# A change to a kernel

A Trainium2 kernel in raw Bass. Each change is traced through the code before it is run; then its result is given, and at the end why.

## The inputs

From the reference program:

~~~python
kernel_name = 'mk_prb_d1_jaxref_r8_b42707'
_drawn_inputs = setup_inputs
def setup_inputs(seed: int=0):
    np.random.seed(seed)
    _w = jnp.asarray
    def _L0_attn_setup():
        import jax, jax.numpy as jnp
        import numpy as np
        B, T, D, R = (4, 256, 128, 32)
        key = jax.random.key(seed)
        kx, ku = jax.random.split(key)
        x = jax.random.normal(kx, (B, T, D), dtype=jnp.float32)
        U = jax.random.normal(ku, (D, R), dtype=jnp.float32) * 0.05
        return {'x': x, 'U': U}
    _L0_attn_in = _L0_attn_setup()
    def _L0_ffn_setup():
        import jax, jax.numpy as jnp
        import numpy as np
        B, S, H = (4, 256, 128)
        E, K = (8, 2)
        I_R, I_S = (4 * H, 8 * H)
        CAP_FACTOR = 1.25
        SCALE = 1.0
        key = jax.random.key(seed)
        ks = jax.random.split(key, 9)
        std = 0.02
        return {'x': jax.random.normal(ks[0], (B, S, H), jnp.float32), 'router_w': std * jax.random.normal(ks[1], (E, H), jnp.float32), 'rg': std * jax.random.normal(ks[2], (E, H, I_R), jnp.float32), 'ru': std * jax.random.normal(ks[3], (E, H, I_R), jnp.float32), 'rd': std * jax.random.normal(ks[4], (E, I_R, H), jnp.float32), 'sg': std * jax.random.normal(ks[5], (H, I_S), jnp.float32), 'su': std * jax.random.normal(ks[6], (H, I_S), jnp.float32), 'sd': std * jax.random.normal(ks[7], (I_S, H), jnp.float32)}
    _L0_ffn_in = _L0_ffn_setup()
    _d = {'L0_attn_x': _L0_attn_in['x'], 'L0_attn_U': _L0_attn_in['U'], 'L0_ffn_router_w': _L0_ffn_in['router_w'], 'L0_ffn_rg': _L0_ffn_in['rg'], 'L0_ffn_ru': _L0_ffn_in['ru'], 'L0_ffn_rd': _L0_ffn_in['rd'], 'L0_ffn_sg': _L0_ffn_in['sg'], 'L0_ffn_su': _L0_ffn_in['su'], 'L0_ffn_sd': _L0_ffn_in['sd']}
    _x0 = _d['L0_attn_x']
    _d['L0_attn_x'] = jax.random.normal(jax.random.fold_in(jax.random.key(seed), 1), (4, 512, 128), dtype=_x0.dtype)
    del _x0
    return _d
def setup_inputs(seed=0):
    import zlib
    import numpy as np
    out = dict(_drawn_inputs(seed))
    spreads = {}
    factors = {'L0_attn_U': 8.0,
     'L0_ffn_router_w': 8.0,
     'L0_ffn_rg': 8.0,
     'L0_ffn_ru': 8.0,
     'L0_ffn_rd': 8.0,
     'L0_ffn_sg': 6.802,
     'L0_ffn_su': 6.762,
     'L0_ffn_sd': 6.765}
    for name, (base, spread) in spreads.items():
        noise = np.random.default_rng([zlib.crc32(name.encode()), seed]).standard_normal(out[name].shape)
        drawn = base * np.exp(spread * noise) if base else spread * noise
        out[name] = jnp.asarray(drawn.astype(out[name].dtype))
    for name, factor in factors.items():
        out[name] = (out[name] * factor).astype(out[name].dtype)
    return out
~~~

## The kernel

This version passes the check below. Parts that the changes do not touch are left out, as marked.

~~~python
from contextlib import ExitStack
import concourse.bass as bass
from concourse import mybir
ALU = mybir.AluOpType
ACT = mybir.ActivationFunctionType
AX_X = mybir.AxisListType.X
F32 = mybir.dt.float32
F32R = mybir.dt.float32r
BF16 = mybir.dt.bfloat16
I32 = mybir.dt.int32
P = 128
LN_EPS = 1e-5
# ... lines 13 to 15 left out
def moe_attention_kernel(nc, x_in, U_in, rw_in, rg_in, ru_in, rd_in, sg_in, su_in, sd_in, out):
    B, S, D = x_in.shape
    R = U_in.shape[1]
    E, _, IR = rg_in.shape
    IS = sg_in.shape[1]
    assert D == P and S == 512 and R == 32 and TOP_K == 2
    T = B * S
    NT = T // P
    TG = S // P
# ... lines 25 to 37 left out
    ON_DVE = [TG // 2] + [TG - 1] * (B - 1)
    WIDE = range(1, EARLY)
    NR = slice(3 * R, 3 * R + 4)
# ... lines 41 to 47 left out
    at = {chunk: q for q, chunk in enumerate(ORDER)}
# ... lines 49 to 68 left out
    def width(q):
        return S if ORDER[q][0] == "block" else CAP
# ... lines 71 to 79 left out
    with ExitStack() as ctx:
        def sb(name, shape, dt=F32):
            return ctx.enter_context(nc.sbuf_tensor(name, shape, dt))
        def sem(name):
            return ctx.enter_context(nc.semaphore(name))
# ... lines 85 to 92 left out
        fill = sb("fill", [P, RW])
        minus_ones = sb("minus_ones", [P, P])
        tri = sb("tri", [P, P], BF16)
        ones_bf = sb("ones_bf", [P, P], BF16)
        ones_f = sb("ones_f", [P, P])
        e_ids = sb("e_ids", [P, E])
        e_ids_i = sb("e_ids_i", [P, E], I32)
        from_lo = sb("from_lo", [P, 1])
        minus_lo = sb("minus_lo", [P, 1])
        first_two = sb("first_two", [P, 1])
        last_two = sb("last_two", [P, 1])
        seg = sb("seg", [P, E * NT])
        place_i = sb("place_i", [P, NT], I32)
        place = sb("place", [P, 2, NT])
        later = sb("later", [P, NT])
# ... lines 108 to 114 stand in the diff
        U_raw = sb("U_raw", [P, R])
        U_hi = sb("U_hi", [P, 3, R], F32R)
        U_lo = sb("U_lo", [P, 3, R], F32R)
        yL = sb("yL", [P, T], F32R)
        yR = sb("yR", [P, T], F32R)
        rden = sb("rden", [P, NT])
        stats = sb("stats", [P, NT, 6])
        mv = sb("mv", [P, NT, 2])
        ve = sb("ve", [P, 2, NT])
        root = sb("root", [P, 2, NT])
        nw_a = sb("nw_a", [P, 2, NT])
        nw_b = sb("nw_b", [P, 2, NT])
        nw_c = sb("nw_c", [P, 2, NT])
        rstd = sb("rstd", [P, 2, NT])
        nmr = sb("nmr", [P, NT])
# ... lines 130 to 163 left out
        def down_weights_of(e):
            s = e % RD
            if s < 2:
                return rd_hi[:, s, :, :], rd_lo[:, s, :, :]
            return rd_more[:, s - 2, 0, :, :], rd_more[:, s - 2, 1, :, :]
        xg = sb("xg", [P, XB, 3, RW])
        xgT_hi = sb("xgT_hi", [P, 2, CAP], F32R)
        xgT_lo = sb("xgT_lo", [P, 2, CAP], F32R)
        silu = sb("silu", [P, 2, S])
        hid_s = sb("hid_s", [P, CS, S])
        hid_hi = sb("hid_hi", [P, PARTS, S], F32R)
        hid_lo = sb("hid_lo", [P, PARTS, S], F32R)
        assert CS == 2 * TG and B % 2 == 0
        assert CS * D + 2 * CR * D <= T
        sd_hi, sd_lo = [t[:, 0:CS * D].rearrange("p (c d) -> p c d", c=CS) for t in (yL, yR)]
# ... lines 179 to 190 stand in the diff
        with ExitStack() as room:
            routed = room.enter_context(nc.sbuf_tensor("routed", [P, 2, NT, D], F32))
        bank = [ctx.enter_context(nc.psum_tensor(f"bank{i}", [P, 512], F32)) for i in range(8)]
        gate_b = [bank[0], bank[2], bank[4]]
        up_b = [bank[1], bank[3], bank[5]]
        up_ring = [bank[1], bank[3], bank[4]]
# ... lines 197 to 202 stand in the diff
            return gate_b[bank_set(q)]
        def up_bank(q):
            return up_b[bank_set(q)] if q < FIRST else up_ring[(q - FIRST) % 3]
        rw_ps = turn_b[1][:, 2 * P:2 * P + E]
        assert 4 * E == P // B
        lg_ps = bank[5][:, 0:NT * E]
        rank_cols = slice(NT * 2 * E, NT * 3 * E)
        rank_ps = bank[5][:, rank_cols].rearrange("p (e t) -> p e t", e=E)
        tot_ps = bank[5][:, NT * 3 * E:NT * 4 * E]
        x_in_s = [sem(f"x_loaded{g}") for g in range(B)]
        rw_loaded, U_loaded = sem("rw_loaded"), sem("U_loaded")
        sw_loaded = [sem(f"sw_loaded{h}") for h in range(3)]
        sd_loaded = sem("sd_loaded")
        ew_loaded = [sem(f"ew_loaded{i}") for i in range(2)]
        rd_loaded = [sem(f"rd_loaded{i}") for i in range(2)]
# ... lines 218 to 220 left out
        scattered = sem("scattered")
# ... lines 222 to 228 left out
        fill_set, fill_zeroed = sem("fill_set"), sem("fill_zeroed")
        ones_set = sem("ones_set")
        wgt_ready = sem("wgt_ready")
        dve_const = sem("dve_const")
        dve_step = sem("dve_step")
        ve_ready = sem("ve_ready")
        root_ready = sem("root_ready")
        rstd_ready, nmr_ready = sem("rstd_ready"), sem("nmr_ready")
        xn_ready = sem("xn_ready")
        xn_ready_act = sem("xn_ready_act")
        rwT_zeroed = sem("rwT_zeroed")
        rwT_turned, rwT_hi_s, rwT_ready = sem("rwT_turned"), sem("rwT_hi_s"), sem("rwT_ready")
        U_hi_s, U_ready = sem("U_hi_s"), sem("U_ready")
        xnT_turned, xnT_hi_s, xnT_ready = sem("xnT_turned"), sem("xnT_hi_s"), sem("xnT_ready")
# ... lines 243 to 248 stand in the diff
        pos_ready = sem("pos_ready")
        slots_ready = sem("slots_ready")
        places_ready = sem("places_ready")
        score_done, prob_ready = sem("score_done"), sem("prob_ready")
        att_done, att_added = sem("att_done"), sem("att_added")
        sw_hi_s, sw_ready, sw_ready_dve = sem("sw_hi_s"), sem("sw_ready"), sem("sw_ready_dve")
        ew_hi_s, ew_split_dve, ew_split_pool = sem("ew_hi_s"), sem("ew_split_dve"), sem("ew_split_pool")
        rd_hi_s, rd_split_dve, rd_split_pool = sem("rd_hi_s"), sem("rd_split_dve"), sem("rd_split_pool")
        xg_turned, xg_hi_s, xg_ready = sem("xg_turned"), sem("xg_hi_s"), sem("xg_ready")
        gate_done, chunk_done = sem("gate_done"), sem("chunk_done")
        silu_ready, hid_ready = sem("silu_ready"), sem("hid_ready")
        first_down, end_down, turned = sem("first_down"), sem("end_down"), sem("turned")
        sd_hi_s, sd_split = sem("sd_hi_s"), sem("sd_split")
        hid_hi_s, hid_split, parts_used = sem("hid_hi_s"), sem("hid_split"), sem("parts_used")
# ... lines 263 to 275 left out
        block = ctx.enter_context(nc.Block())
        @block.sync
        def _(sp):
# ... lines 279 to 290 left out
            def load_x(g):
                sp.dma_start(acc[:, TG * g:TG * g + TG, :], x_v[g]).then_inc(x_in_s[g], 16)
            def load_shared(h, first, last):
                cols = slice(2 * P * first, 2 * P * last)
                sp.dma_start(sw_raw[:, 0, cols], sg_in[:, cols]).then_inc(sw_loaded[h], 16)
                sp.dma_start(sw_raw[:, 1, cols], su_in[:, cols]).then_inc(sw_loaded[h], 16)
# ... lines 297 to 332 left out
            def load_routed(k):
                for g in range(B):
                    sp.dma_start(routed[:, k, TG * g:TG * g + TG, :].rearrange("p t d -> p (t d)"), routed_v[k, g]
# ... lines 336 to 359 left out
            for g in range(B - 1):
                sp.wait_ge(summed, B + g + 1)
                sp.dma_start(out_v[g], acc[:, TG * g:TG * g + TG, :]).then_inc(out_written, 16)
            for h in range(2):
                sp.wait_ge(block_added, B + h)
                sp.dma_start(out_v[B - 1][:, 2 * h:2 * h + 2, :],
                             acc[:, TG * (B - 1) + 2 * h:TG * (B - 1) + 2 * h + 2, :]).then_inc(out_written, 16)
            sp.wait_ge(out_written, 16 * (B + 1))
        @block.gpsimd
        def _(pool):
# ... lines 370 to 374 left out
            G = nc.gpsimd
            G.iota(fill[:, 1:2].bitcast(I32), pattern=[[0, 1]], base=2 * T, channel_multiplier=0
                   ).then_inc(fill_set, 1)
            G.memset(minus_ones[:, :], -1.0)
            after(G.memset(ones_f[:, :], 1.0))
            G.affine_select(out=ident[:, :], in_=ones_f[:, :], compare_op=ALU.is_equal,
                            fill=0.0, base=0, pattern=[[-1, P]], channel_multiplier=1)
            G.affine_select(out=tri[:, :], in_=minus_ones[:, :], compare_op=ALU.is_ge,
                            fill=0.0, base=0, pattern=[[-1, P]], channel_multiplier=1)
            G.iota(place_i[:, :], pattern=[[1, NT]], base=0, channel_multiplier=NT)
            G.iota(slot0_i[:, :, :], pattern=[[CAP, E], [0, NT]], base=0, channel_multiplier=0)
            G.iota(e_ids_i[:, :], pattern=[[1, E]], base=0, channel_multiplier=0).then_inc(ids_set, 1)
            K0 = 3 * R
            G.affine_select(out=first_two[:, :], in_=ones_f[:, 0:1], compare_op=ALU.is_ge,
                            fill=0.0, base=K0 + 1, pattern=[[0, 1]], channel_multiplier=-1)
            G.affine_select(out=last_two[:, :], in_=ones_f[:, 0:1], compare_op=ALU.is_ge,
                            fill=0.0, base=-(K0 + 2), pattern=[[0, 1]], channel_multiplier=1)
            after(G.affine_select(out=from_lo[:, :], in_=minus_ones[:, 0:1], compare_op=ALU.is_ge,
                                  fill=0.0, base=-(K0 + 1), pattern=[[0, 1]], channel_multiplier=1))
            G.affine_select(out=minus_lo[:, :], in_=from_lo[:, :], compare_op=ALU.is_ge,
                            fill=0.0, base=K0 + 2, pattern=[[0, 1]], channel_multiplier=-1)
            G.affine_select(out=seg[:, :].rearrange("p (e t) -> p e t", e=E),
# ... lines 397 to 399 left out
            pool.wait_ge(consts, 1)
            G.memset(xg[TAIL:P, :, 2, :], 0.0).then_inc(xg_padded, 1)
            pool.wait_ge(xg_padded, 1)
            def split_shared(i):
                cols = slice(2 * P * i, 2 * P * (i + 1))
                pool.wait_ge(sw_hi_s, i + 1)
                G.tensor_tensor(sw_lo[:, :, cols], sw_raw[:, :, cols], sw_hi[:, :, cols].bitcast(F32),
                                ALU.subtract).then_inc(sw_ready, 1)
            split_shared(0)
            split_shared(1)
            pool.wait_ge(xnT_turned, 2)
            pool.wait_ge(U_hi_s, 1)
            for j in range(3):
                last = G.tensor_tensor(U_lo[:, j, :], U_raw[:, :], U_hi[:, j, :].bitcast(F32), ALU.subtract)
# ... lines 414 to 419 stand in the diff
            pool.wait_ge(row2_copied, 16)
            pool.wait_ge(wgt_ready, 1)
            pool.wait_ge(places_ready, 1)
            pool.wait_ge(slots_ready, 1)
            for t in range(NT):
                for k, row in enumerate((row1, row2)):
                    G.indirect_dma_start(
                        slots_dram, bass.IndirectOffsetOnAxis(slot_i[:, k, t:t + 1], 0), row[:, t, 0:RW], None,
                        bounds_check=E * CAP - 1, oob_is_err=False).then_inc(scattered, 16)
            def split_weights(e):
                pool.wait_ge(ew_hi_s, 2 * (e + 1))
                hi, lo = weights_of(e)
                G.tensor_tensor(lo, ew_raw[:, e % 2, :, :], hi.bitcast(F32), ALU.subtract).then_inc(ew_split_pool, 1)
            def split_down_weights(e):
                pool.wait_ge(rd_hi_s, e + 1)
                hi, lo = down_weights_of(e)
                G.tensor_tensor(lo, rd_raw[:, e % 2, :, :], hi.bitcast(F32), ALU.subtract).then_inc(rd_split_pool, 1)
            def write_routed(e):
                pool.wait_ge(eo_ready, e + 1)
                for r in range(3):
                    n = P if r < 2 else TAIL
                    G.indirect_dma_start(
# ... lines 442 to 452 left out
        def _(act):
            C = nc.scalar
            def root_of(gs):
                ts = slice(TG * gs[0], TG * (gs[-1] + 1))
                act.wait_ge(ve_ready, pass_of[gs[0]] + 1)
                C.activation(root[:, :, ts], ve[:, :, ts], ACT.Sqrt, scale=0.25).then_inc(root_ready, 1)
            def normalize(g):
                act.wait_ge(nmr_ready, pass_of[g] + 1)
                for t in range(TG * g + ON_DVE[g], TG * g + TG):
                    last = C.activation(xn[:, t, :], acc[:, t, :], ACT.Identity, bias=nmr[:, t:t + 1],
                                        scale=rstd[:, 0, t:t + 1])
                last.then_inc(xn_ready_act, 1)
            def turned_hi(g):
                act.wait_ge(xnT_turned, g + 1)
                C.copy(xnT_hi[:, S * g:S * g + S], turn_b[g % 2][:, :]).then_inc(xnT_hi_s, 1)
            def y_hi(g):
                cols = slice(S * g, S * g + S)
# ... lines 470 to 484 stand in the diff
                             bias=first_two[NR, 0:1], scale=last_two[NR, 0:1]).then_inc(yL_ready, 1)
            def exps(b):
                for j in range(TG):
                    t = TG * b + j
                    act.wait_ge(score_done, t + 1)
                    if j == 0 and b >= 2:
                        act.wait_ge(att_done, 2 * (b - 1))
                    C.activation(probs[:, b % 2, j, :], bank[j][:, :], ACT.Exp, scale=2.0
                                 ).then_inc(prob_ready, 1)
            def silu_chunk(q):
                act.wait_ge(gate_done, q + 1)
                if q >= 2:
                    act.wait_ge(hid_ready, q - 1)
                n = width(q)
                C.activation(silu[:, q % 2, 0:n], gate_bank(q)[:, 0:n], ACT.Silu).then_inc(silu_ready, 1)
            def split_hi(q):
# ... lines 501 to 504 left out
                C.copy(hid_hi[:, w % PARTS, 0:n], up_bank(q)[:, 0:n]).then_inc(hid_hi_s, 1)
            def copy_out(job):
# ... lines 507 to 509 left out
                C.copy(turned_out[:, 0:width(q)], sums_b[:, 0:width(q)]).then_inc(out_copied, 1)
            def round_weights(e, w):
                if w == 0:
# ... lines 513 to 515 left out
                    elif e >= 3:
                        act.wait_ge(att_done, 2 * B)
                C.copy(weights_of(e)[0][:, w, :], ew_raw[:, e % 2, w, :]).then_inc(ew_hi_s, 1)
            def round_down_weights(e):
# ... lines 520 to 522 left out
                elif e >= 2:
                    act.wait_ge(y_ready, B)
                    act.wait_ge(lg_done, 1)
                C.copy(down_weights_of(e)[0], rd_raw[:, e % 2, :, :]).then_inc(rd_hi_s, 1)
            def slots_hi(e):
# ... lines 528 to 530 left out
                C.copy(xgT_hi[:, e % 2, :], turn_b[0][:, 0:CAP]).then_inc(xg_hi_s, 1)
            def round_shared(i):
                cols = slice(2 * P * i, 2 * P * (i + 1))
                act.wait_ge(sw_loaded[min(i, 2)], 32)
                C.copy(sw_hi[:, :, cols], sw_raw[:, :, cols]).then_inc(sw_hi_s, 1)
# ... lines 536 to 541 left out
            C.copy(rwT[:, B - 1, 0:E], rw_ps).then_inc(rwT_hi_s, 1)
            round_shared(1)
            act.wait_ge(U_loaded, 16)
            for j in range(3):
                last = C.copy(U_hi[:, j, :], U_raw[:, :])
            last.then_inc(U_hi_s, 1)
            root_of(PASSES[1])
            silu_chunk(0)
            round_shared(2)
            normalize(1)
            silu_chunk(1)
            normalize(2)
            turned_hi(1)
            normalize(3)
            turned_hi(2)
            silu_chunk(2)
            turned_hi(3)
            round_shared(3)
            silu_chunk(3)
            silu_chunk(4)
            act.wait_ge(lgT_done, B)
            C.copy(lgT[:, :], bank[4][:, :]).then_inc(lgT_copied, 1)
# ... lines 564 to 590 stand in the diff
                if job_after(q) is not None:
                    copy_out(job_after(q))
                silu_chunk(q)
                if q == CLOSE:
                    copy_out(len(JOBS) - 1)
                if q - 1 in nth_split:
                    split_hi(q - 1)
                if kind == "block" and i == WIDE[0]:
                    if c == 0:
                        round_down_weights(0)
                    elif c in (1, 2):
                        round_weights(1, c - 1)
                    elif c == 3:
                        round_down_weights(1)
                    elif c in (4, 5):
                        round_weights(2, c - 4)
                    elif c == 6:
                        round_down_weights(2)
                elif kind == "block" and i == EARLY - 1:
                    if c < 2:
                        round_weights(3, c)
                    elif c == 2:
                        round_down_weights(3)
                    elif c in (3, 4):
                        round_weights(4, c - 3)
                    elif c == 6:
                        slots_hi(0)
                elif kind == "expert":
                    if c == 1 and i + 1 < E:
                        slots_hi(i + 1)
                    if c in (0, 1) and i >= 1 and i + EW - 1 < E:
                        round_weights(i + EW - 1, c)
                    if c == 3 and i >= 1 and i + RD - 1 < E:
                        round_down_weights(i + RD - 1)
        @block.vector
        def _(dve):
            steps = [0]
            V = nc.vector
            def mark(ins):
                steps[0] += 1
                ins.then_inc(dve_step, 1)
            def settle():
                dve.wait_ge(dve_step, steps[0])
            def then(ins):
                mark(ins)
# ... lines 636 to 642 stand in the diff
            dve.wait_ge(ids_set, 1)
            V.tensor_copy(e_ids[:, :], e_ids_i[:, :])
            V.tensor_copy(place[:, 0, :], place_i[:, :])
            then(V.tensor_copy(slot0[:, :, :], slot0_i[:, :, :]))
            V.tensor_scalar(place[:, 1, :], place[:, 0, :], float(T), None, ALU.add)
            V.tensor_scalar(slot_end[:, :, :], slot0[:, :, :], float(CAP), None, ALU.add)
            by_row = ident[:, :].rearrange("p (g i e) -> p g i e", g=B, e=E)
            V.tensor_tensor(fold[:, :, :], by_row[:, :, 0, :], by_row[:, :, 1, :], ALU.add
                            ).then_inc(dve_const, 1)
            def stats_of(g):
                dve.wait_ge(x_in_s[g], 16)
                for t in range(TG * g, TG * g + TG):
                    last = V.bn_stats(stats[:, t, :], acc[:, t, :])
                mark(last)
            def variances_of(gs):
                settle()
                ts = slice(TG * gs[0], TG * (gs[-1] + 1))
# ... lines 660 to 665 left out
            def rstd_of(gs):
                ts = slice(TG * gs[0], TG * (gs[-1] + 1))
# ... lines 668 to 677 left out
            def normalize(g):
                for t in range(TG * g, TG * g + ON_DVE[g]):
                    last = V.tensor_scalar(xn[:, t, :], acc[:, t, :], mv[:, t, 0:1], rstd[:, 0, t:t + 1],
                                           ALU.subtract, ALU.mult)
                last.then_inc(xn_ready, 1)
            def turned_lo(g):
                cols = slice(S * g, S * g + S)
                dve.wait_ge(xnT_hi_s, g + 1)
                V.tensor_tensor(xnT_lo[:, cols], turn_b[g % 2][:, :], xnT_hi[:, cols].bitcast(F32),
                                ALU.subtract).then_inc(xnT_ready, 1)
# ... lines 688 to 690 left out
            def route_logits():
                dve.wait_ge(lg_done, 1)
                then(V.tensor_tensor(z[:, :, :].rearrange("p (g j) e -> p j g e", g=B),
                                     lg_ps.rearrange("p (j g e) -> p j g e", j=TG, g=B),
                                     rms[:, :].rearrange("p (g j o) -> p j g o", g=B, o=1
                                                         ).to_broadcast([P, TG, B, E]), ALU.mult))
                mark(V.tensor_reduce(m1[:, :], z[:, :, :], AX_X, ALU.max))
            def route_best():
                settle()
                then(V.tensor_tensor(z2[:, :, :], z[:, :, :], per_token(m1[:, :]), ALU.subtract))
# ... lines 701 to 730 left out
            def route_slots():
# ... lines 732 to 734 left out
                V.tensor_tensor(pos[:, :, :], incl[:, :, :], rank_ps, ALU.add).then_inc(pos_ready, 1)
                dve.wait_ge(pos_ready, 1)
                then(V.tensor_tensor(over[:, :, :], pos[:, :, :], slot_end[:, :, :], ALU.is_ge))
                then(V.scalar_tensor_tensor(out=flat(slot[:, :, :]), in0=flat(over[:, :, :]),
                                            scalar=float(2 * NO_SLOT), in1=flat(pos[:, :, :]),
                                            op0=ALU.mult, op1=ALU.add))
                for k in range(2):
                    last = V.tensor_tensor(pick[:, k, :, :], chosen[:, k, :, :],
                                           slot[:, :, :].rearrange("p e t -> p t e"), ALU.mult)
                then(last)
                then(V.tensor_reduce(slot_f[:, :, :], pick[:, :, :, :], AX_X, ALU.add))
                V.tensor_scalar(slot_i[:, :, :], slot_f[:, :, :], float(NO_SLOT), None, ALU.min
                                ).then_inc(slots_ready, 1)
            def route_weights():
                dve.wait_ge(e2_ready, 1)
                then(V.tensor_scalar(e2p[:, :], e2[:, :], 1.0, None, ALU.add))
                then(V.reciprocal(row1[:, :, 0], e2p[:, :]))
# ... lines 752 to 767 stand in the diff
                                first_two[NR, 0:1], last_two[NR, 0:1], ALU.mult, ALU.add).then_inc(y_ready, 1)
            def add_attention(b, h):
                dve.wait_ge(att_done, 2 * b + h + 1)
                o = down_b[h][:, 0:2 * (D + 1)].rearrange("p (r c) -> p r c", r=2)
                t = TG * b + 2 * h
                then(V.reciprocal(rden[:, t:t + 2], o[:, :, D]))
                for r in range(2):
                    last = V.scalar_tensor_tensor(out=acc[:, t + r, :], in0=o[:, r, 0:D],
                                                  scalar=rden[:, t + r:t + r + 1], in1=acc[:, t + r, :],
                                                  op0=ALU.mult, op1=ALU.add)
                last.then_inc(att_added, 1)
            def mult_chunk(q):
                kind, i, c = ORDER[q]
                n, up = width(q), up_bank(q)
# ... lines 782 to 785 left out
            def split_lo(q):
                w, n = nth_split[q], width(q)
                dve.wait_ge(hid_hi_s, w + 1)
                V.tensor_tensor(hid_lo[:, w % PARTS, 0:n], up_bank(q)[:, 0:n],
                                hid_hi[:, w % PARTS, 0:n].bitcast(F32), ALU.subtract).then_inc(hid_split, 1)
            def split_weights(e, w):
                dve.wait_ge(ew_hi_s, 2 * e + w + 1)
                hi, lo = weights_of(e)
                V.tensor_tensor(lo[:, w, :], ew_raw[:, e % 2, w, :], hi[:, w, :].bitcast(F32), ALU.subtract
                                ).then_inc(ew_split_dve, 1)
            def split_down_weights(e):
                dve.wait_ge(rd_hi_s, e + 1)
                hi, lo = down_weights_of(e)
                V.tensor_tensor(lo, rd_raw[:, e % 2, :, :], hi.bitcast(F32), ALU.subtract).then_inc(rd_split_dve, 1)
            def slots_lo(e):
                dve.wait_ge(xg_hi_s, e + 1)
                V.tensor_tensor(xgT_lo[:, e % 2, :], turn_b[0][:, 0:CAP],
                                xgT_hi[:, e % 2, :].bitcast(F32), ALU.subtract).then_inc(xg_ready, 1)
            def block_sum(b):
# ... lines 805 to 807 left out
                else:
                    dve.wait_ge(turned, JOBS.index(("block", b)) + 1)
                    dve.wait_ge(att_added, 2 * (b + 1))
                    source = turn_b[1]
                a = acc[:, TG * b:TG * b + TG, :].rearrange("p t d -> p (t d)")
                V.tensor_tensor(a, source[:, :], a, ALU.add).then_inc(block_added, 1)
            def expert_out(e):
# ... lines 815 to 817 left out
                V.tensor_tensor(eo[:, e % 2, :, :], turn_b[1][:, 0:3 * D].rearrange("p (r d) -> p r d", r=3),
                                xg[:, e % XB, :, 0:1].to_broadcast([P, 3, D]), ALU.mult).then_inc(eo_ready, 1)
            def end_block_sum(h):
                dve.wait_ge(end_down, h + 1)
                t = TG * (B - 1) + 2 * h
                a = acc[:, t:t + 2, :].rearrange("p t d -> p (t d)")
                V.tensor_tensor(a, (turn_b[0], sums_b)[h][:, 0:2 * D], a, ALU.add).then_inc(block_added, 1)
            def add_routed(k, g):
# ... lines 826 to 828 left out
                ts = slice(TG * g, TG * g + TG)
# ... lines 830 to 842 left out
            V.tensor_tensor(rwT[:, B - 1, E:2 * E], rw_ps, rwT[:, B - 1, 0:E].bitcast(F32), ALU.subtract
# ... lines 844 to 847 left out
            V.tensor_tensor(sw_lo[:, :, third], sw_raw[:, :, third], sw_hi[:, :, third].bitcast(F32), ALU.subtract
# ... lines 849 to 859 left out
            mark(V.tensor_tensor(rms[:, :], std[:, :], rstd[:, 1, :], ALU.mult))
            mult_chunk(3)
            mult_chunk(4)
            settle()
            route_logits()
            route_best()
            route_first()
            route_next()
            route_second()
            mult_chunk(5)
            route_chosen()
            route_places()
            mult_chunk(6)
            mult_chunk(7)
            route_slots()
            route_weights()
            y_lo(0)
# ... lines 877 to 886 stand in the diff
            add_attention(0, 1)
            for b in range(1, B):
                add_attention(b, 0)
                add_attention(b, 1)
                if b == B - 2:
                    dve.wait_ge(sd_hi_s, 1)
                    V.tensor_tensor(sd_lo, sd[:, :, :], sd_hi.bitcast(F32), ALU.subtract).then_inc(sd_split, 1)
            for q in range(FIRST, len(ORDER)):
                kind, i, c = ORDER[q]
                if q == at["block", B - 1, 0]:
                    dve.wait_ge(block_added, 1)
                mult_chunk(q)
                if q - 1 in nth_split:
                    split_lo(q - 1)
                if q == CLOSE:
                    expert_out(E - 1)
                elif job_after(q) is not None:
# ... lines 904 to 908 left out
                if kind == "block" and i == WIDE[0]:
                    if c < 2:
                        split_weights(0, c)
                    elif c == 2:
                        split_down_weights(0)
                    elif c in (3, 4):
                        split_weights(1, c - 3)
                    elif c == 5:
# ... lines 917 to 919 left out
                elif kind == "block" and i == EARLY - 1:
                    if c == 0:
                        split_down_weights(2)
                    elif c in (1, 2):
                        split_weights(3, c - 1)
                    elif c == 3:
                        split_down_weights(3)
                    elif c in (4, 5):
                        split_weights(4, c - 4)
                    elif c == 6:
                        slots_lo(0)
                elif kind == "expert" and c == 1 and i + 1 < E:
                    slots_lo(i + 1)
                elif kind == "block" and i == B - 1 and c >= CS - 3:
# ... lines 934 to 942 left out
        def _(pe):
            M = nc.tensor.matmul
            def parts(o, w_hi, w_lo, m_hi, m_lo):
                M(o, w_hi, m_hi, start=True, stop=False)
                M(o, w_hi, m_lo, start=False, stop=False)
                return M(o, w_lo, m_hi, start=False, stop=True)
            def warm(n):
                with pe.Fori(0, n, 5):
                    for _ in range(5):
                        M(bank[0][:, 0:P], ones_bf[:, :], ones_bf[:, :], start=True, stop=True)
            def turn(g):
# ... lines 954 to 957 left out
                elif g >= 2:
                    pe.wait_ge(xnT_ready, g - 1)
                for j in range(TG):
                    last = nc.tensor.transpose(turn_b[g % 2][:, P * j:P * j + P], xn[:, TG * g + j, :],
                                               ident[:, :])
                last.then_inc(xnT_turned, 1)
            def logits(g):
                pe.wait_ge(xnT_ready, g + 1)
                pe.wait_ge(silu_ready, 3)
                cols = slice(S * g, S * g + S)
                w = rwT[:, B - 1 - g:2 * B - 1 - g, :].rearrange("p b c -> p (b c)")
                M(bank[4][:, :], w, xnT_hi[:, cols], start=(g == 0), stop=False)
                M(bank[4][:, :], w, xnT_lo[:, cols], start=False, stop=(g == B - 1)).then_inc(lgT_done, 1)
            def fold_logits():
                pe.wait_ge(lgT_copied, 1)
                pe.wait_ge(hid_ready, 3)
                for j in range(TG):
                    last = M(lg_ps[:, B * E * j:B * E * (j + 1)], lgT[:, P * j:P * j + P],
                             fold[:, :, :].rearrange("p g e -> p (g e)"), start=True, stop=True)
                last.then_inc(lg_done, 1)
            def project(g):
# ... lines 979 to 992 stand in the diff
                pe.wait_ge(yL_ready, b + 1)
                for j in range(TG):
                    if b == 0:
                        pe.wait_ge(hid_ready, CS)
                    else:
                        pe.wait_ge(prob_ready, TG * (b - 1) + j + 1)
                    M(bank[j][:, :], yL[0:3 * R + 4, S * b + P * j:S * b + P * j + P],
                      yR[0:3 * R + 4, S * b:S * b + S], start=True, stop=True).then_inc(score_done, 1)
            def attend(b, h):
                pe.wait_ge(prob_ready, TG * (b + 1))
                if b >= 1:
                    pe.wait_ge(att_added, 2 * (b - 1) + h + 1)
# ... lines 1005 to 1011 stand in the diff
                                 probs[:, b % 2, j, P * i:P * i + P], xn_ones[:, TG * b + j, :],
                                 start=(j == 0), stop=(j == TG - 1))
                last.then_inc(att_done, 1)
            def ranks():
                pe.wait_ge(sel_ready, 1)
                s = sel[:, :, :].rearrange("p t e -> p e t")
                M(rank_ps, tri[:, :], s, start=True, stop=False)
                M(rank_ps, ones_f[0:1, :], slot0[0:1, :, :], start=False, stop=True)
                M(tot_ps.rearrange("p (e t) -> p e t", e=E), ones_bf[:, :], s, start=True, stop=True).then_inc(rank_done, 1)
            def up_chunk(q, w_hi, w_lo, m_hi, m_lo, between=None):
                n, up = width(q), up_bank(q)
                before = q - 3 if q < 5 else q - 2
                if q >= 3:
                    pe.wait_ge(silu_ready, before + 1)
                parts(gate_bank(q)[:, 0:n], w_hi(0), w_lo(0), m_hi, m_lo).then_inc(gate_done, 1)
# ... lines 1027 to 1031 left out
                elif q < FIRST + 2:
                    pe.wait_ge(hid_ready, FIRST)
                elif q == FIRST + 2:
                    pe.wait_ge(att_added, 2 * B - 1)
                elif q - 3 in nth_split:
# ... lines 1037 to 1039 left out
                parts(up[:, 0:n], w_hi(1), w_lo(1), m_hi, m_lo).then_inc(chunk_done, 1)
            def first_chunk():
                w_hi, w_lo = sw_hi[:, :, 0:P], sw_lo[:, :, 0:P]
                m_hi, m_lo = xnT_hi[:, 0:S], xnT_lo[:, 0:S]
# ... lines 1044 to 1046 left out
                M(gate, w_hi[:, 0, :], m_hi, start=True, stop=False)
                M(up, w_hi[:, 1, :], m_hi, start=True, stop=False)
                pe.wait_ge(sw_ready, 1)
                M(gate, w_lo[:, 0, :], m_hi, start=False, stop=False)
                M(up, w_lo[:, 1, :], m_hi, start=False, stop=False)
                pe.wait_ge(xnT_ready, 1)
                M(gate, w_hi[:, 0, :], m_lo, start=False, stop=True).then_inc(gate_done, 1)
                M(up, w_hi[:, 1, :], m_lo, start=False, stop=True).then_inc(chunk_done, 1)
            def up_of_block(b, c, between=None):
# ... lines 1056 to 1058 left out
                elif b == 0:
                    pe.wait_ge(sw_ready, min(c // 2 + 1, 3))
                up_chunk(at["block", b, c], lambda m: sw_hi[:, m, P * c:P * c + P],
                         lambda m: sw_lo[:, m, P * c:P * c + P],
                         xnT_hi[:, S * b:S * b + S], xnT_lo[:, S * b:S * b + S], between)
            def down_tile(o, i, cs=range(CS)):
                for c in cs:
                    last = M(o, hid_s[:, c, P * i:P * i + P], sd[:, c, :],
                             start=(c == 0), stop=(c == CS - 1))
                return last
            def down_first_block(tiles):
                if 0 in tiles:
                    pe.wait_ge(lgT_copied, 1)
                    pe.wait_ge(sd_loaded, 16)
                    pe.wait_ge(hid_ready, CS)
                for i in tiles:
                    last = down_tile(down_b[0][:, D * i:D * i + D], i)
                if TG - 1 in tiles:
                    last.then_inc(first_down, 1)
            def down_end_block():
                b = B - 1
                first, second = turn_b[0], sums_b
# ... lines 1081 to 1090 left out
            def down_chunk(q):
# ... lines 1092 to 1103 left out
                elif c == 0:
                    pe.wait_ge(out_copied, job)
                pe.wait_ge(hid_split, w + 1)
                M(sums_b[:, 0:n], w_hi, hid_hi[:, w % PARTS, 0:n], start=(c == 0), stop=False)
                M(sums_b[:, 0:n], w_hi, hid_lo[:, w % PARTS, 0:n], start=False, stop=False)
                M(sums_b[:, 0:n], w_lo, hid_hi[:, w % PARTS, 0:n], start=False, stop=close).then_inc(parts_used, 1)
            def turn_out(job):
                pe.wait_ge(out_copied, job + 1)
                if job == 0:
                    pe.wait_ge(y_ready, B)
# ... lines 1114 to 1119 left out
                for i in range(TG if JOBS[job][0] == "block" else 3):
                    last = nc.tensor.transpose(turn_b[1][:, P * i:P * i + P],
                                               turned_out[:, P * i:P * i + P], ident[:, :])
                last.then_inc(turned, 1)
            def turn_slots(e):
                pe.wait_ge(xg_loaded[e % XB], 32 * (e // XB + 1))
                if e == 0:
                    pe.wait_ge(y_ready, B)
                else:
                    pe.wait_ge(xg_ready, e)
                for r in range(3):
                    last = nc.tensor.transpose(turn_b[0][:, P * r:P * r + P], xg[:, e % XB, r, 2:RW], ident[:, :])
# ... lines 1132 to 1142 left out
            pe.wait_ge(rw_loaded, 16)
            nc.tensor.transpose(rw_ps, rw_raw[:, :], ident[0:E, 0:E]).then_inc(rwT_turned, 1)
            warm(10)
            first_chunk()
            up_of_block(0, 1)
            up_of_block(0, 2)
            up_of_block(0, 3, between=lambda: turn(1))
            up_of_block(0, 4, between=lambda: turn(2))
            turn(3)
            pe.wait_ge(rwT_ready, 1)
            for g in range(B):
                logits(g)
            pe.wait_ge(U_ready, 1)
            project(0)
            pe.wait_ge(dve_const, 1)
# ... lines 1158 to 1181 stand in the diff
                    up_of_block(i, c, (lambda: down_chunk(END)) if q == CLOSE else None)
                else:
                    up_of_expert(i, c)
                for p in chunks_down(q):
                    down_chunk(p)
                if q == CLOSE:
                    turn_out(len(JOBS) - 1)
                elif job_after(q) is not None:
                    turn_out(job_after(q))
                if (kind, i, c) == ("block", EARLY - 1, 5):
                    turn_slots(0)
                elif kind == "expert" and c == 0 and i + 1 < E:
                    turn_slots(i + 1)
            down_end_block()
_INS = ['L0_attn_x', 'L0_attn_U', 'L0_ffn_router_w', 'L0_ffn_rg', 'L0_ffn_ru', 'L0_ffn_rd',
# ... lines 1197 to 1216 left out
~~~

## The check

Each version is built for the chip and then run in the instruction-level simulator with its race detector on. The run must end, and the outputs must be finite and agree with the reference within bounds. A version can fail by a data race, a semaphore race, a deadlock, NaN or inf, wrong values, a read of memory that it has not written, or a refusal by the build. The simulator fills memory that was never written with NaN and refuses most reads of bytes that still belong to an earlier tile. The race detector takes semaphore waits and drains, with what follows from them, as order. Queue order serves between TensorE's matmuls and transposes, except in the row-tile case below; on another engine it does not order a compute instruction's write after an earlier compute instruction's read, whatever the distance. It also counts as data races, when nothing orders them, two engines on one PSUM bank and 32-partition quadrant, reads included; two matmuls from different row tiles of one tiling mode into one bank and quadrant; and two Pool instructions in which different Q7 cores both read or both write the same 16 partitions, the cores being counted from each operand's start partition. A wait on an engine's compute instruction covers its earlier compute instructions. Most reads of SBUF or PSUM bytes last written under another tensor's name are refused, padding included.

## Change 1, to the kernel above

~~~diff
--- before.py
+++ after.py
@@ -108,7 +108,7 @@
         slot0_i = sb("slot0_i", [P, E, NT], I32)
         slot0 = sb("slot0", [P, E, NT])
         slot_end = sb("slot_end", [P, E, NT])
-        half = sb("half", [R, 4])
+        half = sb("half", [2 * R, 4], F32R)
         rw_raw = sb("rw_raw", [E, D])
         rwT = sb("rwT", [P, 2 * B - 1, P // B], F32R)
         fold = sb("fold", [P, B, E])
@@ -179,12 +179,13 @@
         rd_hi, rd_lo = [t[:, CS * D:CS * D + 2 * CR * D].rearrange("p (s c d) -> p s c d", s=2, c=CR)
                         for t in (yL, yR)]
         turned_out = sb("turned_out", [P, S])
+        lgT = turned_out
         eo = sb("eo", [P, 2, 3, D])
         with ExitStack() as room:
             probs = room.enter_context(nc.sbuf_tensor("probs", [P, 2, TG, S], F32))
-            ysq = room.enter_context(nc.sbuf_tensor("ysq", [R, 2, S], F32))
+            ysq = room.enter_context(nc.sbuf_tensor("ysq", [2 * R, 2, S], F32))
+            ysq_parts = room.enter_context(nc.sbuf_tensor("ysq_parts", [2 * R, 2, S], F32R))
             norm_parts = room.enter_context(nc.sbuf_tensor("norm_parts", [P, S], F32R))
-            lgT = room.enter_context(nc.sbuf_tensor("lgT", [P, S], F32))
         with ExitStack() as room:
             ew_more = room.enter_context(nc.sbuf_tensor("ew_more", [P, 2, 2, 2, IR], F32R))
             rd_more = room.enter_context(nc.sbuf_tensor("rd_more", [P, 2, 2, CR, D], F32R))
@@ -197,6 +198,7 @@
         down_b = [bank[4], bank[5]]
         sums_b = bank[5]
         turn_b = [bank[6], bank[7]]
+        y_b = [bank[6], bank[7], bank[5], bank[6]]
         def bank_set(q):
             return q if q < 3 else (q - 3) % 2 if q < FIRST else (q - FIRST) % 2
         def gate_bank(q):
@@ -243,6 +245,7 @@
         lgT_done, lgT_copied, lg_done = sem("lgT_done"), sem("lgT_copied"), sem("lg_done")
         y_done, y_hi_s, y_ready = sem("y_done"), sem("y_hi_s"), sem("y_ready")
         ysq_ready, n_done, nhi_ready = sem("ysq_ready"), sem("n_done"), sem("nhi_ready")
+        ysq_hi_s, ysq_split_pool, ysq_split_dve = sem("ysq_hi_s"), sem("ysq_split_pool"), sem("ysq_split_dve")
         norm_split, yL_ready = sem("norm_split"), sem("yL_ready")
         e2_asked, e2_ready = sem("e2_asked"), sem("e2_ready")
         sel_ready, rank_done = sem("sel_ready"), sem("rank_done")
@@ -414,6 +417,10 @@
             last.then_inc(U_ready, 1)
             pool.wait_ge(xnT_turned, B)
             split_shared(3)
+            for g in range(2):
+                pool.wait_ge(ysq_hi_s, g + 1)
+                G.tensor_tensor(ysq_parts[R:2 * R, g, :], ysq[R:2 * R, g, :],
+                                ysq_parts[R:2 * R, g, :].bitcast(F32), ALU.subtract).then_inc(ysq_split_pool, 1)
             pool.wait_ge(slots_emptied, 16)
             pool.wait_ge(xn_ready, B)
             pool.wait_ge(xn_ready_act, B)
@@ -470,15 +477,18 @@
                 act.wait_ge(y_done, g + 1)
                 if g >= 2:
                     act.wait_ge(n_done, g - 1)
-                C.activation(ysq[:, g % 2, :], turn_b[g % 2][0:R, :], ACT.Square).then_inc(ysq_ready, 1)
-                C.copy(yL[0:3 * R, cols], turn_b[g % 2][0:3 * R, :])
-                C.copy(yR[0:3 * R, cols], turn_b[g % 2][0:3 * R, :]).then_inc(y_hi_s, 1)
+                C.activation(ysq[:, g % 2, :], y_b[g][0:2 * R, :], ACT.Square).then_inc(ysq_ready, 1)
+                C.copy(yL[0:3 * R, cols], y_b[g][0:3 * R, :])
+                C.copy(yR[0:3 * R, cols], y_b[g][0:3 * R, :]).then_inc(y_hi_s, 1)
+            def ysq_hi(g):
+                act.wait_ge(ysq_ready, g + 1)
+                C.copy(ysq_parts[:, g % 2, :], ysq[:, g % 2, :]).then_inc(ysq_hi_s, 1)
             def n_hi(g):
                 act.wait_ge(n_done, g + 1)
                 if g > 0:
                     act.wait_ge(y_ready, g)
                     act.wait_ge(yL_ready, g)
-                C.copy(norm_parts[NR, :], turn_b[g % 2][NR, :]).then_inc(nhi_ready, 1)
+                C.copy(norm_parts[NR, :], y_b[g][NR, :]).then_inc(nhi_ready, 1)
             def n_left(g):
                 act.wait_ge(norm_split, g + 1)
                 C.activation(yL[NR, S * g:S * g + S], norm_parts[NR, :].bitcast(F32), ACT.Identity,
@@ -564,27 +574,31 @@
             y_hi(0)
             y_hi(1)
             silu_chunk(5)
-            n_hi(0)
             silu_chunk(6)
             silu_chunk(7)
+            ysq_hi(0)
+            ysq_hi(1)
             act.wait_ge(e2_asked, 1)
             C.activation(e2[:, :], m2[:, :], ACT.Exp).then_inc(e2_ready, 1)
+            n_hi(0)
+            y_hi(2)
+            ysq_hi(2)
             n_left(0)
             n_hi(1)
-            y_hi(2)
+            y_hi(3)
             exps(0)
             n_left(1)
             n_hi(2)
-            y_hi(3)
+            ysq_hi(3)
             exps(1)
             n_left(2)
             n_hi(3)
+            exps(2)
             n_left(3)
-            exps(2)
+            exps(3)
             round_weights(0, 0)
             round_weights(0, 1)
             act.wait_ge(sd_loaded, 16)
-            exps(3)
             C.copy(sd_hi, sd[:, :, :]).then_inc(sd_hi_s, 1)
             for q in range(FIRST, len(ORDER)):
                 kind, i, c = ORDER[q]
@@ -636,7 +650,7 @@
                 settle()
             V.memset(fill[:, 0:1], 0.0)
             V.memset(fill[:, 2:RW], 0.0).then_inc(fill_zeroed, 1)
-            V.memset(half[:, :], -0.5)
+            V.memset(half[:, :].bitcast(F32), -0.5)
             V.memset(rwT[:, :, :].bitcast(F32), 0.0).then_inc(rwT_zeroed, 1)
             V.memset(ones_bf[:, :], 1.0).then_inc(ones_set, 1)
             V.memset(row1[:, :, RW:RW + 1], 1.0)
@@ -752,16 +766,20 @@
                 V.tensor_tensor(row2[:, :, 0], row1[:, :, 0], e2[:, :], ALU.mult).then_inc(wgt_ready, 1)
             def y_lo(g):
                 cols = slice(S * g, S * g + S)
-                ps = turn_b[g % 2]
+                ps = y_b[g]
                 dve.wait_ge(y_hi_s, g + 1)
                 V.tensor_tensor(yR[R:2 * R, cols], ps[R:2 * R, :], yL[R:2 * R, cols].bitcast(F32),
                                 ALU.subtract)
                 V.tensor_tensor(yL[2 * R:3 * R, cols], ps[2 * R:3 * R, :],
                                 yR[2 * R:3 * R, cols].bitcast(F32), ALU.subtract)
+            def ysq_lo(g):
+                dve.wait_ge(ysq_hi_s, g + 1)
+                V.tensor_tensor(ysq_parts[R:2 * R, g % 2, :], ysq[R:2 * R, g % 2, :],
+                                ysq_parts[R:2 * R, g % 2, :].bitcast(F32), ALU.subtract).then_inc(ysq_split_dve, 1)
             def n_lo(g):
                 dve.wait_ge(nhi_ready, g + 1)
                 V.scalar_tensor_tensor(out=norm_parts[NR, :], in0=norm_parts[NR, :].bitcast(F32),
-                                       scalar=minus_lo[NR, 0:1], in1=turn_b[g % 2][NR, :],
+                                       scalar=minus_lo[NR, 0:1], in1=y_b[g][NR, :],
                                        op0=ALU.mult, op1=ALU.add).then_inc(norm_split, 1)
                 dve.wait_ge(norm_split, g + 1)
                 V.tensor_scalar(yR[NR, S * g:S * g + S], norm_parts[NR, :].bitcast(F32),
@@ -877,10 +895,12 @@
             n_lo(0)
             y_lo(1)
             n_lo(1)
+            ysq_lo(2)
             block_sum(0)
             dve.wait_ge(block_added, 1)
             y_lo(2)
             n_lo(2)
+            ysq_lo(3)
             y_lo(3)
             add_attention(0, 0)
             n_lo(3)
@@ -979,14 +999,19 @@
                 cols = slice(S * g, S * g + S)
                 if g < 2:
                     pe.wait_ge(xnT_ready, B + g - 1)
+                elif g == 2:
+                    pe.wait_ge(pos_ready, 1)
                 else:
-                    pe.wait_ge(y_ready, g - 1)
-                parts(turn_b[g % 2][0:3 * R, :], U_hi[:, :, :].rearrange("p j r -> p (j r)"),
+                    pe.wait_ge(y_ready, 1)
+                parts(y_b[g][0:3 * R, :], U_hi[:, :, :].rearrange("p j r -> p (j r)"),
                       U_lo[:, :, :].rearrange("p j r -> p (j r)"), xnT_hi[:, cols], xnT_lo[:, cols]
                       ).then_inc(y_done, 1)
             def norms(g):
-                pe.wait_ge(ysq_ready, g + 1)
-                M(turn_b[g % 2][NR, :], half[:, :], ysq[:, g % 2, :], start=True, stop=True
+                if g < 2:
+                    pe.wait_ge(ysq_split_pool, g + 1)
+                else:
+                    pe.wait_ge(ysq_split_dve, g - 1)
+                M(y_b[g][0:4, :], half[:, :], ysq_parts[:, g % 2, :], start=True, stop=True
                   ).then_inc(n_done, 1)
             def scores(b):
                 pe.wait_ge(y_ready, b + 1)
@@ -1005,7 +1030,7 @@
                 elif h == 0:
                     pe.wait_ge(block_added, 1)
                 else:
-                    pe.wait_ge(pos_ready, 1)
+                    pe.wait_ge(y_ready, 3)
                 for i in range(2 * h, 2 * h + 2):
                     for j in range(TG):
                         last = M(down_b[h][:, (D + 1) * (i % 2):(D + 1) * (i % 2 + 1)],
@@ -1158,24 +1183,26 @@
             fold_logits()
             project(1)
             up_of_block(0, 5)
-            norms(0)
             for c in range(6, CS):
                 up_of_block(0, c)
             ranks()
+            down_first_block([0])
+            norms(0)
+            project(2)
+            down_first_block([1])
             norms(1)
-            down_first_block(range(0, TG - 1))
-            project(2)
+            down_first_block([2])
+            project(3)
             scores(0)
-            down_first_block(range(TG - 1, TG))
+            down_first_block([TG - 1])
             norms(2)
-            project(3)
             for b in range(B):
+                attend(b, 0)
                 if b + 1 < B:
                     scores(b + 1)
-                attend(b, 0)
+                attend(b, 1)
                 if b == 0:
                     norms(3)
-                attend(b, 1)
             for q in range(FIRST, len(ORDER)):
                 kind, i, c = ORDER[q]
                 if kind == "block":
~~~

### Trace

**Step 1. The hunks in order.**
- `half` goes from [R, 4] to [2R, 4] = [64, 4], F32R.
- `lgT` becomes an alias of `turned_out`. `ysq` grows to 64 rows, and `ysq_parts` [64, 2, 512] F32R is new.
- `y_b = [bank6, bank7, bank5, bank6]` replaces `turn_b[g % 2]` for projections.
- Semaphores `ysq_hi_s`, `ysq_split_pool` and `ysq_split_dve` are added.
- Pool subtracts rows 32:64 of `ysq_parts` for g = 0, 1.
- ScalarE: `y_hi` squares 64 rows, `ysq_hi` rounds them, `n_hi` reads `y_b[g][NR, :]`, and the calls are reordered.
- VectorE: the memset of `half` goes through a bitcast, `y_lo` and `n_lo` use `y_b[g]`, and `ysq_lo` handles g = 2, 3.
- TensorE: `project` gets new waits, `norms` writes `y_b[g][0:4, :]`, `attend(0,1)` waits `y_ready` 3, and the call order changes.

**Step 2. Is `lgT` over `turned_out` safe?** ScalarE writes it at `C.copy(lgT[:, :], bank[4][:, :])`, and `fold_logits` reads it. The next writer is `copy_out`, called only in the FIRST loop, after `n_hi(0)` has waited for `norms(0)`, which TensorE issues after `fold_logits`. Both uses carry one tensor name. Closed.

**Step 3. Are the `ysq` and `ysq_parts` slots reused safely?**
- `y_hi(2)` rewrites `ysq[:, 0]` after `n_done` ≥ 1. `norms(0)` signals that after `ysq_split_pool` ≥ 1, so Pool has read both buffers.
- `ysq_hi(2)` rewrites `ysq_parts[:, 0]` after the same `n_done`.
- `y_hi(3)` waits `n_done` ≥ 2, which does the same for slot 1.
- Rows 32:64 of y repeat rows 0:32, since `U_hi` holds U three times. The hi squares lie in rows 0:32 and the remainder in 32:64, and a K = 64 contraction with -0.5 gives -|y|²/2. The arithmetic is sound.

**Step 4. Are the operands legal?** Pool touches only SBUF. `half` and `ysq_parts` are both F32R and start at partition 0. The output has 4 rows by 512 fp32, one bank, starting at partition 0. `half` is filled by a 4-byte memset of -0.5 through the bitcast. No refusal appears.

**Step 5. Bank 5 for g = 2.** `project(2)` waits `pos_ready` ≥ 1, from the VectorE add that reads `rank_ps`; the logits read came earlier on that engine. The `tot_ps` read is in lines left out. `attend(0, 1)` overwrites bank 5 after `y_ready` ≥ 3, which `n_lo(2)` raises after `nhi_ready` 3. That wait also covers the earlier ScalarE reads.

**Step 6. Bank 6 for g = 3.** `project(3)` waits `y_ready` ≥ 1, so `y_lo(0)`, `n_hi(0)` and `n_lo(0)` are done with it. `norms(0)` writes quadrant 0 of bank 6, while `y_lo(0)` may still read `ps[R:2*R]` and `ps[2*R:3*R]`, quadrants 1 and 2. The Trainium skill's page on PSUM says accesses in different quadrants of one bank run clean. The ScalarE reads of quadrant 0 precede `ysq_hi(0)`, on which the split depends. No conflict there.

**Step 7. Is there a cycle?**
- TensorE: `ranks`, tile 0 (needs `hid_ready` 8), `norms(0)` (Pool split 1), `project(2)` (`pos_ready` 1), tile 1, `norms(1)`, tile 2, `project(3)` (`y_ready` 1), `scores(0)`, tile 3, `norms(2)`.
- ScalarE: `ysq_hi(0)`, `ysq_hi(1)`, Exp, `n_hi(0)`, `y_hi(2)`, `ysq_hi(2)`, `n_left(0)`, `n_hi(1)`, `y_hi(3)`, `exps(0)`. Their TensorE waits are already listed; Exp also waits on VectorE for `e2_asked`, and `n_left(0)` for `norm_split` 1.
- `n_hi(2)` needs `norms(2)`, which needs `ysq_lo(2)`; that needs `ysq_hi_s` 3, raised earlier. `norms(3)` stands after `attend(0, 1)` and needs `ysq_lo(3)`, which precedes `add_attention(0, 0)` on VectorE.
- Middle trip b = 1: `attend(1,0)` needs `att_added` 1, and `scores(2)` needs `yL_ready` 3 from `n_left(2)`, issued before `exps(2)`.
- Last: `scores(3)` needs `yL_ready` 4 from `n_left(3)`, after `exps(2)`, which needs only `score_done` 12 and `att_done` 2.

No cycle among the printed waits.

**Step 8. Do the norms arrive where they are read?** The write is `M(y_b[g][0:4, :], half[:, :], ysq_parts[:, g % 2, :], ...)`: partitions 0 to 3. The reads are `C.copy(norm_parts[NR, :], y_b[g][NR, :])` and `in1=y_b[g][NR, :]` in `n_lo`. `NR = slice(3 * R, 3 * R + 4)` is 96 to 99. The old code wrote `turn_b[g % 2][NR, :]`. `project` writes only rows 0:96, so nothing puts the norms in rows 96:99.

**Step 9. What do rows 96:99 hold?** Bank 6 holds the transpose by `turn(2)`, four 128-column pieces over all 128 partitions; bank 7 holds that of `turn(3)`. Bank 5 holds logits, ranks, totals and remains of an up chunk. All were written under the same tensor names. So for g = 0 the read is initialised, finite xn data, dims 96 to 99 of tokens, of size about 1. It is not an unwritten read, and later writers of quadrant 3 remain behind `y_ready`, so it is not a race either.

**Step 10. What follows numerically?** Masks: `first_two` is 1 in rows 96, 97 and `last_two` is 1 in 98, 99. Meant exponent: 2(yi·yj - |yi|²/2 - |yj|²/2) = -|yi - yj|², at most about 0. Now the norms are replaced by values of about 1. xn has unit variance and U has std 0.05 × 8 = 0.4, so a component of y has variance about 128 × 0.16 = 20.5, and |y|² over 32 is about 655. On the diagonal, `ACT.Exp, scale=2.0` takes an argument near 1310, where fp32 exp overflows above about 88. `exps(0)` therefore writes inf into `probs`.

**Step 11. Does it remain in the output?** `attend` multiplies inf by xn of both signs and by the ones column, giving infinite or NaN sums. `reciprocal` of inf is 0, and inf × 0 is NaN in `acc`, which goes to `out`.

**Step 12. Weighing.** The one fault is the misplaced norm output, certain on every schedule. Its stale inputs are finite, but the unshifted exponential overflows in the first score block, before any comparison of values. Wrong finite values would need exponents under 88, far from 655 × 2. The forecast is inf in `probs` and then NaN in the output.

Verdict before the run: it produces NaN or inf (chance of passing: 2 in 100).

### Result

The version failed with a data race.

~~~text
RaceCondition: Serialization hazard (Pool instruction with Q7 core 0 reading SBUF partitions 32-47 then Pool instruction with Q7 core 2 reading SBUF partitions 32-47): the earlier instruction is Pool instruction #27 and engine Pool is only synchronized with Pool instructions through #25 when the current instruction issues; two Q7 cores both reading, or both writing, the same 16 SBUF partitions at the same time can corrupt data and hang the Pool engine (seen on trn2 hardware). Make the Pool engine wait for the earlier instruction's completion before it issues the current one.
Earlier instruction:
I-188 :  PL TensorTensor wait:S[ysq_hi_s]>=2 out=[dt.float32r@ysq_parts_set+33280:[[1024, 32], [1, 512]]] in=[dt.float32@ysq_set+33280:[[1024, 32], [1, 512]], dt.float32@ysq_parts_set+33280:[[1024, 32], [1, 512]]] op=AluOpType.subtract  update:S[ysq_split_pool]++1
Current instruction:
I-198 :  PL DMACopy out=[dt.float32@slots_dram_set:[[130, 2560], [1, 130]]] in=[dt.float32@row1_set:[[2096, 128], [1, 130]], dt.int32@slot_i_set:[[32, 128], [1, 1]], R[Pool_val_2559_196]] queue=qPoolDynamic mode=Copy oob_is_err=False cce_op=AluOpType.bypass single_packet=False ant_dge_precooked=False  update:S[scattered]+=16
~~~

## Trying a fix

The message sets Pool instruction #27, I-188, against I-198, the first slot scatter. I-188 waits `ysq_hi_s` 2, so it is the g = 1 subtraction; starting at partition 32, it gives partitions 32-47 to core 0. The scatter reads `slot_i` from partition 0, so core 2 takes them. Pool was synchronized only through #25. The change's new Pool loop is followed by no wait on its own completion; `ysq_split_pool` reaches TensorE only. A repair can supply that wait: once, at 2, after the loop, before any further Pool work. Both subtractions share start partitions, so none is needed between them. Step 8's misplaced norms are a second fault: `norms` writes rows 0:4, while `n_hi` and `n_lo` read `NR`. Redirecting both reads keeps the F32R output at partition 0.

~~~diff
--- before.py
+++ after.py
@@ -422,4 +422,5 @@
                 G.tensor_tensor(ysq_parts[R:2 * R, g, :], ysq[R:2 * R, g, :],
                                 ysq_parts[R:2 * R, g, :].bitcast(F32), ALU.subtract).then_inc(ysq_split_pool, 1)
+            pool.wait_ge(ysq_split_pool, 2)
             pool.wait_ge(slots_emptied, 16)
             pool.wait_ge(xn_ready, B)
@@ -489,5 +490,5 @@
                     act.wait_ge(y_ready, g)
                     act.wait_ge(yL_ready, g)
-                C.copy(norm_parts[NR, :], y_b[g][NR, :]).then_inc(nhi_ready, 1)
+                C.copy(norm_parts[NR, :], y_b[g][0:4, :]).then_inc(nhi_ready, 1)
             def n_left(g):
                 act.wait_ge(norm_split, g + 1)
@@ -780,5 +781,5 @@
                 dve.wait_ge(nhi_ready, g + 1)
                 V.scalar_tensor_tensor(out=norm_parts[NR, :], in0=norm_parts[NR, :].bitcast(F32),
-                                       scalar=minus_lo[NR, 0:1], in1=y_b[g][NR, :],
+                                       scalar=minus_lo[NR, 0:1], in1=y_b[g][0:4, :],
                                        op0=ALU.mult, op1=ALU.add).then_inc(norm_split, 1)
                 dve.wait_ge(norm_split, g + 1)
~~~

The count 2 is raised by the two subtractions alone, so the wait ends and orders both before the scatters. The norm reads now meet the rows that `norms` writes; ScalarE reads quadrant 0 after `n_done`, VectorE after `nhi_ready`, and `y_lo` stays in quadrants 1 and 2. The new risk is a build refusal of a read at partition 0 feeding partition 96, or a hidden race in left-out lines. Passing is more likely than not. Chance of passing: 77 in 100.

The patched version passed the check.

The run confirms that the Pool order and the redirected reads together pass the check; neither was run alone, and no chip ran the patched version. The wait cures the hazard, because it holds the scatters until both subtractions have completed. Between it and the scatters the printed Pool lines are only waits, so the one thing given up is overlap of the scatters with the subtractions. Nothing of the change is undone. The message does not name the operand that core 2 reads in the scatter; `slot_i` starts at partition 0.

## Why change 1 failed

The deciding rule, two cores reading the same 16 partitions with the cores counted from each operand's start, comes from the check. The Trainium skill's GPSIMD page adds that consecutive Pool instructions are no barrier between cores. Before the change, `split_shared(3)` was the last printed compute there, and it starts at partition 0 like the scatters. The hazard is real on trn2: a chip could corrupt data or hang the Pool engine.

The trace in hindsight. The forecast was wrong. Step 4 disposed of the new Pool instruction with "Pool touches only SBUF", and step 3 treated it only as a reader to be waited for by others. No step counted its cores from partition 32 or looked at its Pool neighbours. `ysq_parts[R:2 * R, g, :]` beside `slot_i[:, k, t:t + 1]` shows the shifted start, and the waits printed between them show no `ysq_split_pool`. The printed kernel has the pattern to copy: the memset of `xg[TAIL:P, :, 2, :]` is followed by `pool.wait_ge(xg_padded, 1)`.

Step 12 called the misplaced norms "the one fault", so it was wrong there too. Step 8 itself stands by the printed lines. The infinities of steps 10 to 12 were not shown by any run, since the race ended the first run. The patched version reads `y_b[g][0:4, :]` where the matmul writes, so it does not have that fault.

To carry over. When a change adds or moves a Pool instruction, count the cores of each operand from that operand's start partition, and compare them with those of the Pool instructions before and after it, DMAs issued from Pool included. Where different cores both read or both write the same 16 partitions, look for a wait, direct or through another engine, by which the earlier instruction has completed before the later one issues.
